# A change to a kernel

A Trainium2 kernel in raw Bass. Each change is traced through the code before it is run; then its result is given, and at the end why.

## The inputs

From the reference program:

~~~python
kernel_name = 'mk_conv_attn_hybrid_d2_conv_nhwc256_r4_748602'
~~~

The reference program's inputs, by name, type and shape:

~~~text
x: float32 [8, 16, 16, 64]
L0_conv_om_kernel: float32 [3, 3, 64, 27]
L0_conv_om_bias: float32 [27]
L0_conv_kernel: float32 [576, 64]
L0_conv_bias: float32 [1, 1, 1, 64]
L1_attn_ln_gamma: float32 [64]
L1_attn_ln_beta: float32 [64]
L1_attn_f_in_proj_w: float32 [256, 64]
L1_attn_f_conv_w: float32 [128, 1, 4]
L1_attn_f_conv_b: float32 [128]
L1_attn_f_x_proj_w: float32 [48, 128]
L1_attn_f_dt_proj_w: float32 [128, 16]
L1_attn_f_dt_proj_b: float32 [128]
L1_attn_f_A_log: float32 [128, 16]
L1_attn_f_D: float32 [128]
L1_attn_f_out_proj_w: float32 [64, 128]
L1_attn_b_in_proj_w: float32 [256, 64]
L1_attn_b_conv_w: float32 [128, 1, 4]
L1_attn_b_conv_b: float32 [128]
L1_attn_b_x_proj_w: float32 [48, 128]
L1_attn_b_dt_proj_w: float32 [128, 16]
L1_attn_b_dt_proj_b: float32 [128]
L1_attn_b_A_log: float32 [128, 16]
L1_attn_b_D: float32 [128]
L1_attn_b_out_proj_w: float32 [64, 128]
L1_ffn_W_gat: float32 [64, 16]
L1_ffn_att_src: float32 [4, 4]
L1_ffn_att_dst: float32 [4, 4]
L1_ffn_b_gat: float32 [16]
L1_ffn_ln_gamma: float32 [16]
L1_ffn_ln_beta: float32 [16]
L1_ffn_W1: float32 [4, 64, 128]
L1_ffn_b1: float32 [4, 128]
L1_ffn_W2: float32 [4, 128, 64]
L1_ffn_b2: float32 [4, 64]
L1_ffn_edge_index: int32 [2, 262144]
~~~

## The kernel

This version passes the check below. Parts that the changes do not touch are left out, as marked.

~~~python
from contextlib import ExitStack
import concourse.bass as bass
from concourse import mybir
P = 128
BATCH, HEIGHT, WIDTH, C = 8, 16, 16, 64
SEQ = HEIGHT * WIDTH
T = BATCH * SEQ
NT = T // P
K2 = 9
OM = 3 * K2
OMW = 32
DI, DS, DTR, TAPS = 128, 16, 16, 4
SEQP = SEQ + 2 * (TAPS - 1)
HALF = T // 2
EDGES = 262144
EPP = EDGES // P
LAST = T - 1
HI, LO = 32, 64
HCH = 296
CHUNKS = [(e, min(HCH, EPP - e)) for e in range(0, EPP, HCH)]
CAP = 56
W = 56
ROUNDS = CAP // 8
OMQ = 4
TPQ = NT // OMQ
POOL_TAPS = 5
NPO = T // P
W_AT = (0, 14, 28, 42, W)
# ... lines 29 to 35 stand in the diff
FOLD = C + ROW
JB = 6
J_BANK = ((0, 6, 2), (6, 12, 3), (12, 16, 0))
WMAMBA = 2 * 8 * 16
HID = 2 * C
LW = 32
BIG = 1.0e30
LEFT_COLUMN = 8 + (P // LW) * 33
LEFT_ROUND = 4 + 8 * LEFT_COLUMN
# ... lines 45 to 49 left out
AX = mybir.AxisListType.X
# ... lines 51 to 61 left out
def program(nc, a, out):
    with ExitStack() as ctx:
# ... lines 64 to 67 left out
        ps = ctx.enter_context(nc.psum_tensor("ps", [P, 8, 512], F32))
        def banks(lo, n, parts=P):
            return ps[0:parts, lo:lo + n, :].rearrange("p b n -> p (b n)")
        class Arena:
            def __init__(self, name, words):
                self.mem, self.words, self.top = sb(name, [P, words]), words, 0
            def __call__(self, n, dt=F32, parts=P):
                lo, words = self.top, n if dt != BF16 else (n + 1) // 2
                self.top += words
                assert self.top <= self.words, self.top
                v = self.mem[0:parts, lo:lo + words]
                return v if dt == F32 else v.bitcast(dt)
        ident = sb("ident", [P, P])
# ... lines 81 to 99 left out
        in_w = [sb(f"in_w{d}", [P, 2 * DI]) for d in range(2)]
        w_tap = [sb(f"w_tap{d}", [P, TAPS // 2, DI]) for d in range(2)]
        vec = [sb(f"vec{d}", [P, 3]) for d in range(2)]
        xp_w = [sb(f"xp_w{d}", [P, 96]) for d in range(2)]
        xd_w = [sb(f"xd_w{d}", [DTR, DI]) for d in range(2)]
        dt_w = [sb(f"dt_w{d}", [P, DI]) for d in range(2)]
        dp_w = [sb(f"dp_w{d}", [DTR, DI]) for d in range(2)]
# ... lines 107 to 137 left out
        dig = sb("dig", [P, 2, CAP])
        base_b = sb("base_b", [P, P], BF16)
        ell = sb("ell", [P, 2, W])
        ell_i = sb("ell_i", [P, 3, W], I32)
        src_idx = sb("src_idx", [P, W], I32)
        jslot = sb("jslot", [P, 2, W])
        pen = sb("pen", [P, NPO, W])
# ... lines 145 to 147 left out
        nleft = sb("nleft", [P, 2])
        nleft_i = sb("nleft_i", [1, 2], I32)
# ... lines 150 to 168 left out
        o_wt = [g4[:].rearrange("p h x j -> p (h x j)")[0:C, DI * d:DI * d + DI] for d in range(2)]
# ... lines 170 to 179 left out
        ar = Arena("arena", 26800)
        one_hi = ar(HI * HCH, BF16).rearrange("p (v e) -> p v e", v=HI)
        one_lo = ar(LO * HCH, BF16).rearrange("p (v e) -> p v e", v=LO)
        s_buf = [ar(K2 * SEQ).rearrange("p (k y x) -> p k y x", k=K2, x=WIDTH)]
        s_t = [ar(2 * K2 * P).rearrange("p (n q) -> p n q", n=2 * K2) for _ in range(2)]
        xk = [ar(2 * K2 * C).rearrange("p (t n) -> p t n", t=2) for _ in range(2)]
        wy = ar(NT * K2 * HEIGHT).rearrange("p (t k y) -> p t k y", t=NT, k=K2)
        wy_end = ar.top
        ar.top = 0
        src_i = ar(EPP, I32)
        dst_i = ar(EPP, I32)
        e_tmp = ar(EPP)
        e_tm2 = ar(EPP)
        e_int = ar(EPP, I32)
        x_dup = ar(NT * 2 * C).rearrange("p (t r c) -> p t r c", t=NT, r=2)
        ar.top = wy_end
        cw_b = [ar(TAPS * DI).rearrange("p (k c) -> p k c", k=TAPS) for _ in range(2)]
        om_t = s_t[1].rearrange("p n q -> p (n q)")[:, 0:TPQ * P]
        ar.top = 0
        xnt = ar(BATCH * SEQP).rearrange("p (b s) -> p b s", b=BATCH)
        x0_at = ar.top
        xs, zs, dtv, uu = ([ar(T)] for _ in range(4))
        bc3 = [ar(T, BF16) for _ in range(2)]
        wg_t = xs[0][0:HE, 0:2 * C]
        loop_at = ar.top
        da = [ar(HALF) for _ in range(2)]
        hh = [ar(HALF) for _ in range(2)]
        gg = [ar(HALF) for _ in range(2)]
        x1_at = ar.top
# ... lines 209 to 224 stand in the diff
        hid = [ar(HID * 8) for _ in range(2)]
        assert ar.top <= x0_at + 2 * T
        ar.top = x0_at + 2 * T
        a_e, b_e = (ar(HEADS * NPO * W).rearrange("p (h j w) -> p h j w", h=HEADS, j=NPO) for _ in range(2))
        eo = ar(NPO * EXP * C).rearrange("p (j e c) -> p j e c", j=NPO, e=EXP)
        assert ar.top <= x1_at
        diff_t = b_e.rearrange("p h j w -> p (h j w)")[:, 0:T // 2]
        left_p = b_e.rearrange("p h j w -> p (h j w)")[:, 0:EXP * NPO * LW].rearrange("p (x j w) -> p x j w", x=EXP, j=NPO)
        ar.top = x1_at
        left_w = ar(HEADS * NPO * LW).rearrange("p (h j w) -> p h j w", h=HEADS, j=NPO)
        assert ar.top <= x1_at + T
# ... lines 236 to 238 left out
        def chunk_exp(wc):
            return banks(2, 2)[:, 0:HEADS * NPO * wc].rearrange("p (h j w) -> p h j w", h=HEADS, j=NPO)
# ... lines 241 to 244 left out
        ar.top = x1_at + T
        prod = ar(HE * NPO * WC_MAX)
        ar.top = x1_at + 2 * T
# ... lines 248 to 251 left out
        cmp1, cmp2 = (ar(NPO * EXP * EXP).rearrange("p (j a b) -> p j a b", j=NPO, a=EXP) for _ in range(2))
        br = Arena("arena2", 10528)
        xpad = br(BATCH * (HEIGHT + 2) * (WIDTH + 2)).rearrange("p (b y x) -> p b y x", b=BATCH, x=WIDTH + 2)
        xc = br(T, parts=C).rearrange("p (b q) -> p b q", b=BATCH)
        wx = br(NT * K2 * WIDTH).rearrange("p (t k x) -> p t k x", t=NT, k=K2)
        xn2 = wx.rearrange("p t k x -> p (t k x)")[:, 0:NT * 2 * C].rearrange("p (t r c) -> p t r c", t=NT, r=2)
        s2_at = br.top
        s_buf.append(br(K2 * SEQ).rearrange("p (k y x) -> p k y x", k=K2, x=WIDTH))
        s_rows = [b.rearrange("p k y x -> p k (y x)") for b in s_buf]
# ... lines 261 to 266 stand in the diff
        assert br.top <= own_end
        br.top = 0
        b2_rest = br(EXP * C, parts=64)
        b2_part = br(EXP * C, BF16, parts=96)
        br.top = own_end
        resb = br(NPO * C).rearrange("p (j c) -> p j c", j=NPO)
        nb = br(W * ROW).rearrange("p (w r) -> p w r", w=W)
        t2 = br(NPO * C).rearrange("p (j c) -> p j c", j=NPO)
        nb_t = br(ROW * WC_MAX)
        res_d = nc.dram_tensor("res_scratch", [T, C], F32).ap()
        tab_d = nc.dram_tensor("node_rows", [T, ROW], F32).ap()
        cnt_d = nc.dram_tensor("hist_scratch", [4, T], F32).ap()
        left_d = nc.dram_tensor("left_scratch", [1, P * (ROW + 1)], F32).ap()
        names = """x_in edge_in wconv_in gb_in wmamba_in cw_in wffn_in att_in pool_step xdup_in ident_ready const_ready dve_step act_step
            xt_ready stats_ready pair_ready var_ready std_ready gn_ready xhat_ready xhat2_ready xc_ready
            ompad_ready omt_psum omt_ready om_ready om_read off_ready abs_step wx_ready
            hat_ready s_ready s2_ready st_psum st_ready xk_psum xk_ready conv_out t1_ready
            onehot_ready onehot_used hist_ready hist_out hist_back
            ln_var ln_std res_ready res_out res_back xn_ready xn2_ready xnt_psum xnt_ready taps_ready
# ... lines 286 to 292 stand in the diff
        s = {n: sem(n) for n in names}
        block = ctx.enter_context(nc.Block())
        PRE = ("f_", "b_")
        edge_v = a["edges"].rearrange("r (p e) -> r p e", p=P)
        @block.sync
        def _(sp):
            x_tiles = a["x"].rearrange("(t p) c -> p t c", p=P)
            for r in range(2):
                sp.dma_start(x_dup[:, :, r, :], x_tiles).then_inc(s["xdup_in"], 16)
# ... lines 302 to 307 left out
            sp.dma_start(b_cv[:], a["bias"]).then_inc(s["wconv_in"], 16)
# ... lines 309 to 311 left out
            for d, pre in enumerate(PRE):
                sp.dma_start(cw_b[d], a[pre + "conv_w"].to_broadcast([P, TAPS * DI])
                             .rearrange("p (k c) -> p k c", k=TAPS)).then_inc(s["cw_in"], 16)
                for r in range(2):
                    sp.dma_start(in_w[d][C * r:C * r + C, :], a[pre + "in_w"]).then_inc(s["cw_in"], 16)
            for d, pre in enumerate(PRE):
                sp.dma_start(vec[d][:], a[pre + "vec"]).then_inc(s["wmamba_in"], 16)
                sp.dma_start(xd_w[d][:], a[pre + "xd_w"]).then_inc(s["wmamba_in"], 16)
                for r in range(3):
                    sp.dma_start(xp_w[d][:, 32 * r:32 * r + 32], a[pre + "xp_w"][:, DTR:DTR + 2 * DS]).then_inc(s["wmamba_in"], 16)
                sp.dma_start(dp_w[d][:], a[pre + "dp_w"]).then_inc(s["wmamba_in"], 16)
                sp.dma_start(neg_a[d][:], a[pre + "a_log"]).then_inc(s["wmamba_in"], 16)
                sp.dma_start(o_w[d][:, 0:C], a[pre + "o_w"]).then_inc(s["wmamba_in"], 16)
# ... lines 325 to 337 left out
            for g in range(NT // TPQ):
                sp.wait_ge(s["res_ready"], g + 1)
                sp.dma_start(res_d.rearrange("(t p) c -> p t c", p=P)[:, TPQ * g:TPQ * g + TPQ], x_tok[:, TPQ * g:TPQ * g + TPQ]).then_inc(s["res_out"], 16)
            sp.wait_ge(s["res_out"], 16 * (NT // TPQ))
            sp.wait_ge(s["xn_ready"], NT // TPQ)
            sp.dma_start(resb, res_d.rearrange("(p j) c -> p j c", p=P)).then_inc(s["res_back"], 16)
            sp.wait_ge(s["hist_ready"], 1)
# ... lines 345 to 350 left out
            sp.dma_start(last[:], tab_d[LAST:T, :].to_broadcast([P, ROW])).then_inc(s["last_in"], 16)
# ... lines 352 to 358 left out
        def _(g):
            k = Link(g, s["pool_step"])
            k(g.memset(ident[:], 0.0))
            k(g.affine_select(out=ident[:], in_=ident[:], compare_op=ALU.not_equal, fill=1.0, base=0,
                              pattern=[[-1, P]], channel_multiplier=1))
            g.sem_inc(s["ident_ready"], 1)
# ... lines 365 to 405 left out
            for i in range(NT):
# ... lines 407 to 421 left out
                elif i == 7:
                    g.wait_ge(s["wmamba_in"], WMAMBA)
                    for d in range(2):
                        g.tensor_tensor(diag_d[d][:], ident[:], vec[d][:, 2:3].to_broadcast([P, P]), ALU.mult).then_inc(s["diag_ready"], 1)
                        g.wait_ge(s["diag_ready"], d + 1)
            for d in range(2):
                g.wait_ge(s["mid_ready"], d + 1)
                g.tensor_tensor(bc3[d][0:32, :], r1[0:32, :], bc3[d][0:32, :], ALU.subtract).then_inc(s["bc_ready"], 1)
                g.wait_ge(s["dt_ready"], d + 1)
                g.tensor_tensor(uu[d], dtv[d], xs[d], ALU.mult).then_inc(s["uu_ready"], 1)
            g.wait_ge(s["bc_ready"], 2)
            for blk in range(4):
                with g.Fori(0, DS // 2) as it:
                    for e in range(2):
                        n = it * 2 + (16 * blk + e)
                        g.wait_ge(s["scan_ready"], n + 3)
                        g.wait_ge(s["c_ready"], n + 2)
                        g.wait_ge(s["g_used"], n + 1)
                        g.tensor_tensor(gg[e], hh[e], cs[e], ALU.mult).then_inc(s["g_ready"], 1)
            g.sem_inc(s["pause_step"], 1)
            g.wait_ge(s["left_known"], 1)
# ... lines 443 to 476 left out
        def _(pe):
# ... lines 478 to 540 left out
            for i in range(NT):
                pe.wait_ge(s["s_ready"], i + 1)
                pe.wait_ge(s["s2_ready"], i + 1)
                for q in range(3):
# ... lines 545 to 547 left out
                    for v in range(6):
                        t = 6 * q + v
                        m = pe.transpose(ps[:, 2 * (n % 2) + v // 4, (v % 4) * P:(v % 4) * P + P],
                                         s_rows[i % 2][:, t // 2, (t % 2) * P:(t % 2) * P + P], ident[:])
                    m.then_inc(s["st_psum"], 1)
                if i < NT - 2:
                    xk_part(4 + 2 * i)
                if i == NT - 2:
# ... lines 556 to 558 left out
                    pe.wait_ge(s["xk_ready"], 2 * NT)
                    pe.matmul(ps[0:HE, 7, 0:2 * C], w_gat[:], cent, start=True, stop=True).then_inc(s["fold_psum"], 1)
                    pe.matmul(ps[:, 7, 192:192 + HE], cent, w_gat[:], start=True, stop=True).then_inc(s["fold_psum"], 1)
                elif i == NT - 1:
# ... lines 563 to 567 left out
                if i == NT - 2:
                    pe.wait_ge(s["fold_ready"], 3)
                    pe.matmul(ps[:, 7, 192 + HE:192 + ROW], wg_t, att_blk, start=True, stop=True).then_inc(s["fold_psum"], 1)
                if i < NT - 2:
# ... lines 572 to 574 left out
            pe.wait_ge(s["own_ready"], 1)
            pe.wait_ge(s["fold_ready"], 7)
            for c in range(CAP):
                m = pe.matmul(ps[:, 7, 0:P], tri[:], own1[:, c, :], start=(c == 0), stop=(c == CAP - 1))
            m.then_inc(s["base_psum"], 1)
            conv_tail(NT - 1)
            for i in range(NT):
                if i in (0, NT - TPQ):
                    pe.wait_ge(s["xn2_ready"], 1 + (i > 0))
# ... lines 584 to 652 stand in the diff
                for q in range(2):
                    m = pe.matmul(ps[:, 6 * e + q, :], sel[:, i0].to_broadcast([96, P]),
                                  bc3[d][0:96, hf * HALF + 512 * q:hf * HALF + 512 * q + 512], start=True, stop=True)
                m.then_inc(s["b_psum"], 1)
            def rows_c(d, hf, i0, n):
                pe.wait_ge(s["c_ready"], n + 1)
                for q in range(2):
                    m = pe.matmul(ps[:, 2 + q, :], sel[:, i0].to_broadcast([96, P]),
                                  bc3[d][0:96, hf * HALF + 512 * q:hf * HALF + 512 * q + 512], start=True, stop=True)
                m.then_inc(s["c_psum"], 1)
            def add_state(n, e):
                pe.wait_ge(s["g_ready"], n + 3)
                for q in range(2):
                    m = pe.matmul(ps[:, 4 + q, :], ident[:], gg[e][:, 512 * q:512 * q + 512], start=False, stop=True, skip_group_check=True)
                m.then_inc(s["g_used"], 1)
            def first_rows(blk):
                d, hf = blk // 2, blk % 2
                pe.wait_ge(s["bc_ready"], d + 1)
                for e in range(2):
                    rows(d, hf, slice(e, e + 1), 16 * blk + e, e)
                    rows_c(d, hf, slice(DS + e, DS + e + 1), 16 * blk + e)
            pe.wait_ge(s["z_ready"], 4)
            pe.wait_ge(s["rest_ready"], 4)
            pe.wait_ge(s["diag_ready"], 2)
            first_rows(0)
            for blk in range(4):
                d, hf = blk // 2, blk % 2
                for e in range(2):
                    rows(d, hf, slice(2 + e, 3 + e), 16 * blk + 2 + e, e)
                    rows_c(d, hf, slice(DS + 2 + e, DS + 3 + e), 16 * blk + 2 + e)
                if blk:
                    pe.wait_ge(s["yg_ready"], blk)
                for q in range(2):
                    c0 = hf * HALF + 512 * q
                    pe.matmul(ps[:, 4 + q, :], diag_d[d][:], xs[d][:, c0:c0 + 512], start=True, stop=True)
# ... lines 688 to 702 left out
            def out_first(grp):
                j0, j1, bank = J_BANK[grp]
                for j in range(j0, j1, 2):
                    pe.matmul(ps[:, bank, FOLD * (j - j0):FOLD * (j - j0) + 2 * FOLD], res_t[:, j // 2, :], fold, start=(j == j0), stop=True,
                              skip_group_check=True)
                for j in range(j0, j1):
                    pe.matmul(token_out(grp, j), zs[0][:, j:T:NPO], o_w[0][:], start=False, stop=True, skip_group_check=True)
            pe.wait_ge(s["rest_t_ready"], 1)
            pe.wait_ge(s["yg_ready"], 2)
            pe.wait_ge(s["c_ready"], 4 * DS + 1)
# ... lines 713 to 716 left out
            pe.wait_ge(s["scan_ready"], 4 * DS + 1)
            out_first(2)
            pe.wait_ge(s["yg_ready"], 4)
            for grp in range(3):
                for j in range(J_BANK[grp][0], J_BANK[grp][1]):
                    m = pe.matmul(token_out(grp, j), zs[1][:, j:T:NPO], o_w[1][:], start=False, stop=True, skip_group_check=True)
# ... lines 723 to 749 left out
            for n in range(2 * EXP):
# ... lines 751 to 753 left out
                for r in range(2):
                    rr = slice(C * r, C * r + C)
# ... lines 756 to 761 left out
        def _(act):
# ... lines 763 to 768 left out
            for b in range(BATCH):
                f(xpad[C:P, b, 1:1 + HEIGHT, 0:WIDTH], ps[C:P, b // 2, (b % 2) * SEQ:(b % 2) * SEQ + SEQ].rearrange("p (y x) -> p y x", x=WIDTH),
                  ACT.Identity, scale=gnv[C:P, 1, b:b + 1], bias=gnv[C:P, 2, b:b + 1]).then_inc(s["xhat2_ready"], 1)
            act.wait_ge(s["xhat_ready"], BATCH)
            f(xc.rearrange("p b (y x) -> p b y x", x=WIDTH), xpad[0:C, :, 1:1 + HEIGHT, 1:1 + WIDTH], ACT.Copy).then_inc(s["xc_ready"], 1)
            f(pause[:, 3:4], ident[:, 0:1], ACT.Sigmoid)
            act.wait_ge(s["omt_psum"], 1)
            f(om_t, ps[:, 4, :], ACT.Copy).then_inc(s["omt_ready"], 1)
            def hats(q):
                ii = slice(TPQ * q, TPQ * q + TPQ)
                act.wait_ge(s["off_ready"], q + 1)
                f(wx[:, ii], wx[:, ii], ACT.Abs, bias=pl[:]).then_inc(s["abs_step"], 1)
                f(wy[:, ii], wy[:, ii], ACT.Abs, bias=ph[:]).then_inc(s["abs_step"], 1)
                act.wait_ge(s["abs_step"], 2 * q + 1)
                f(wx[:, ii], wx[:, ii], ACT.Relu, scale=-1.0, bias=1.0)
                act.wait_ge(s["abs_step"], 2 * q + 2)
                f(wy[:, ii], wy[:, ii], ACT.Relu, scale=-1.0, bias=1.0)
                f(msk[:, ii], om[:, ii, 2 * K2:OM], ACT.Sigmoid).then_inc(s["hat_ready"], 1)
            def xk_copy(n):
                b, tau, hf = n // 4, (n // 2) % 2, n % 2
                act.wait_ge(s["xk_psum"], n + 1)
                if b >= 2:
                    act.wait_ge(s["conv_out"], 2 * b - 2)
                f(xk[b % 2][:, tau, 288 * hf:288 * hf + 288], ps[:, 7, 0:288], ACT.Copy).then_inc(s["xk_ready"], 1)
            def ln_root(n):
                sl = slice(TPQ * (n // 2), TPQ * (n // 2) + TPQ)
                act.wait_ge(s["ln_var"], n + 1)
                f(lns[:, 4, sl], lns[:, 3, sl], ACT.Sqrt).then_inc(s["ln_std"], 1)
            for n in range(4):
                xk_copy(n)
            hats(0)
            for i in range(NT):
                if i >= 2:
                    act.wait_ge(s["conv_out"], i - 1)
                for q in range(3):
                    n = 3 * i + q
                    act.wait_ge(s["st_psum"], n + 1)
# ... lines 806 to 813 stand in the diff
                    f(wg_t, ps[0:HE, 7, 0:2 * C], ACT.Copy).then_inc(s["fold_ready"], 1)
                    for r in range(2):
                        rr, at = slice(C * r, C * r + C), FOLD * r + C
# ... lines 817 to 822 stand in the diff
                        rr, at = slice(C * r, C * r + C), FOLD * r + C + HE
                        f(fold[rr, at:at + HEADS], ps[rr, 7, 192 + HE:192 + ROW], ACT.Copy).then_inc(s["fold_ready"], 1)
                elif i == NT - 1:
                    act.wait_ge(s["fold_psum"], 5)
# ... lines 827 to 833 stand in the diff
                sl = slice(0, NT - TPQ) if part == 0 else slice(NT - TPQ, NT)
                act.wait_ge(s["xn_ready"], 3 + part)
# ... lines 836 to 841 stand in the diff
            for part in range(2):
                act.wait_ge(s["xnt_psum"], part + 1)
                bb = slice(0, 6) if part == 0 else slice(6, 8)
                for r in range(2):
                    rr = slice(C * r, C * r + C)
                    f(xnt[rr, bb, TAPS - 1 - r:TAPS - 1 - r + SEQ], ps[rr, 3 * part:3 + part, :].rearrange("p b n -> p (b n)").rearrange("p (b s) -> p b s", s=SEQ),
                      ACT.Identity, scale=gb[rr, 0:1], bias=gb[rr, 1:2]).then_inc(s["xnt_ready"], 1)
            act.wait_ge(s["wmamba_in"], WMAMBA)
            for d in range(2):
                f(neg_a[d][:], neg_a[d][:], ACT.Exp).then_inc(s["nega_ready"], 1)
            for d in range(2):
                act.wait_ge(s["nega_ready"], d + 1)
                f(neg_a[d][:], neg_a[d][:], ACT.Copy, scale=-1.0).then_inc(s["nega_ready"], 1)
            for d in range(2):
                act.wait_ge(s["dtw_psum"], 2)
                f(dt_w[d][:], ps[:, 7, DI * d:DI * d + DI], ACT.Copy).then_inc(s["dtw_ready"], 1)
            cols = [slice(HALF * hf, HALF * hf + HALF) for hf in range(2)]
# ... lines 859 to 889 stand in the diff
                act.wait_ge(s["dt_ready"], d + 1)
                act.wait_ge(s["da_zero"], 2 + d)
                lo = 1 - d
                for hf in range(2):
                    blk, c0 = 2 * d + hf, hf * HALF
                    src = dtv[d][:, c0:c0 + HALF].rearrange("p (b s) -> p b s", s=SEQ)[:, :, lo:lo + SEQ - 1]
                    with act.Fori(0, DS // 2) as it:
                        for e in range(2):
                            n = it * 2 + (16 * blk + e)
                            act.wait_ge(s["scan_ready"], n + 1)
                            f(da[e].rearrange("p (b s) -> p b s", s=SEQ)[:, :, lo:lo + SEQ - 1], src, ACT.Exp,
                              scale=neg_a[d][:, bass.ds(it * 2 + e, 1)]).then_inc(s["da_ready"], 1)
                            act.wait_ge(s["c_psum"], n + 1)
                            act.wait_ge(s["g_ready"], n + 1)
                            f(cs[e], banks(2, 2), ACT.Copy).then_inc(s["c_ready"], 1)
            f(pause[:, 3:4], ident[:, 0:1], ACT.Sqrt)
            act.wait_ge(s["ln_var"], 9)
            f(lns[:, 4, :], lns[:, 3, :], ACT.Sqrt).then_inc(s["ln_std"], 1)
            for q in range(2):
                act.wait_ge(s["vt_psum"], q + 1)
                f(vt[:, 512 * q:512 * q + 512], ps[:, 6 + q, :], ACT.Copy).then_inc(s["vt_ready"], 1)
            def hidden(n):
                h, e = n // EXP, n % EXP
                act.wait_ge(s["hid_psum"], n + 1)
                if n >= 2:
                    act.wait_ge(s["eo_psum"], n - 1)
                f(hid[n % 2], banks(6, 2), ACT.Gelu, bias=b1[:, e:e + 1]).then_inc(s["hid_ready"], 1)
                if e == 0 and h:
                    experts_read(0)
            def experts_read(h):
                act.wait_ge(s["eo_psum"], EXP * h + EXP)
                for hf in range(2):
                    j0 = 8 * h + 4 * hf
                    f(eo[:, j0:j0 + 4].rearrange("p j e c -> p (j e c)"), banks(4 * hf, 2), ACT.Copy).then_inc(s["eo_read"], 1)
            for n in range(EARLY):
                hidden(n)
            act.wait_ge(s["e_in"], 1)
            f(g1[:], g1[:], ACT.Exp).then_inc(s["exp_ready"], 1)
            f(g2[:], g2[:], ACT.Exp).then_inc(s["exp_ready"], 1)
            rounds = act.value_load(nleft_i[0:1, 0:1], min_val=0, max_val=EPP)
            with act.If(rounds > 0):
                with act.Fori(0, rounds) as r:
                    with act.Fori(0, 8 * (P // LW)) as c:
                        n = r * (8 * (P // LW)) + c
                        act.wait_ge(s["left_e"], n + 1)
                        f(g1[:], g1[:], ACT.Exp).then_inc(s["left_exp"], 1)
                        f(left_w, left_w, ACT.Exp).then_inc(s["left_exp"], 1)
            for n in range(EARLY, MIDDLE):
                hidden(n)
            for c in range(WCH):
                act.wait_ge(s["e_in"], c + 2)
# ... lines 941 to 948 stand in the diff
            act.wait_ge(s["ln_var"], 11)
            f(gate[:], gate[:], ACT.Exp).then_inc(s["ln_std"], 1)
        @block.vector
        def _(v):
            k = Link(v, s["dve_step"])
            def bc(ap, axis, n):
                shape = list(ap.unsqueeze(axis).shape)
                shape[axis] = n
                return ap.unsqueeze(axis).to_broadcast(shape)
            tt, ts, stt = v.tensor_tensor, v.tensor_scalar, v.scalar_tensor_tensor
            v.sem_inc(s["c_ready"], 1)
            v.sem_inc(s["g_ready"], 2)
            v.sem_inc(s["g_used"], 2)
            v.sem_inc(s["scan_ready"], 2)
            v.memset(pause[:], 0.0)
            for b in range(BATCH):
                if b % 2 == 0:
                    v.wait_ge(s["xt_ready"], b // 2 + 1)
                k.go(v.bn_stats(out=st6[:, b, :], in_=ps[:, b // 2, (b % 2) * SEQ:(b % 2) * SEQ + SEQ]))
# ... lines 968 to 977 left out
            k(tt(gnv[:, 0, :], gnm[:, :, 1], gnv[:, 0, :], ALU.subtract))
# ... lines 979 to 983 left out
            for b in range(BATCH):
                ts(xpad[0:C, b, 1:1 + HEIGHT, 1:1 + WIDTH], ps[0:C, b // 2, (b % 2) * SEQ:(b % 2) * SEQ + SEQ].rearrange("p (y x) -> p y x", x=WIDTH),
                   gnm[0:C, b, 0:1], gnv[0:C, 1, b:b + 1], ALU.subtract, ALU.mult).then_inc(s["xhat_ready"], 1)
            k(ts(pi_tmp[:, 0:1], iota_pi[:], 4, None, ALU.arith_shift_right))
# ... lines 988 to 993 left out
            k.go(stt(out=keys[:, 0:EPP], in0=dst_i, scalar=float(T), in1=src_i, op0=ALU.mult, op1=ALU.add))
# ... lines 995 to 998 left out
            def offsets(q):
                ii = slice(TPQ * q, TPQ * q + TPQ)
                for i2 in range(2):
                    jj = slice(TPQ * q + i2, TPQ * q + TPQ, 2)
# ... lines 1003 to 1005 left out
            def masks(q):
                ii = slice(TPQ * q, TPQ * q + TPQ)
# ... lines 1008 to 1012 left out
            k(ts(e_int, dst_i, 6, None, ALU.arith_shift_right))
# ... lines 1014 to 1017 left out
            k(stt(out=e_tm2, in0=dst_i, scalar=float(T), in1=e_tmp, op0=ALU.is_lt, op1=ALU.mult))
            k(stt(out=keys[:, 0:EPP], in0=keys[:, 0:EPP], scalar=1.0, in1=e_tm2, op0=ALU.add, op1=ALU.mult))
# ... lines 1020 to 1072 left out
            def extract(r):
                k(v.max(out=comp[:, 8 * r:8 * r + 8], in_=keys[:, 0:EPP]))
                k.go(v.match_replace(out=keys[:, 0:EPP], in_to_replace=comp[:, 8 * r:8 * r + 8], in_values=keys[:, 0:EPP], imm_value=0.0))
            def taps(i):
                if i >= 2:
                    v.wait_ge(s["st_psum"], 3 * i - 3)
                kk = slice(0, K2 - POOL_TAPS)
# ... lines 1080 to 1109 left out
            k(ts(int_a[:, 0, :], key_i[:], 15, None, ALU.arith_shift_right))
            k(v.tensor_copy(owner[:], int_a[:, 0, :]))
            k(v.tensor_copy(owner_b[:], owner[:]))
            k(ts(int_a[:, 0, :], key_i[:], 4, 127, ALU.arith_shift_right, ALU.bitwise_and))
            k(ts(dig[:, 0, :], int_a[:, 0, :], 1.0, None, ALU.add))
            k(ts(int_a[:, 1, :], key_i[:], 11, 15, ALU.arith_shift_right, ALU.bitwise_and))
# ... lines 1116 to 1118 left out
            k(tt(same[:, 1:CAP], owner[:, 1:CAP], owner[:, 0:CAP - 1], ALU.is_equal))
            k(v.tensor_tensor_scan(run[:], same[:], same[:], 0.0, ALU.mult, ALU.add))
            v.wait_ge(s["xk_psum"], 2 * NT)
            tt(own1, bc(iota_n[:], 1, CAP), bc(owner_b[:], 2, P), ALU.is_equal).then_inc(s["own_ready"], 1)
            conv_sum(NT - 3)
            ln_second(2)
            v.wait_ge(s["onehot_used"], len(CHUNKS))
            v.tensor_copy(hist_s[:], ps[:, 4, 0:LO]).then_inc(s["hist_ready"], 1)
            for r in range(2):
                rr = slice(C * r, C * r + C)
                k(v.memset(xnt[rr, :, 0:TAPS - 1 - r], 0.0))
                m = v.memset(xnt[rr, :, TAPS - 1 - r + SEQ:SEQP], 0.0)
                if r:
                    m.then_inc(s["da_zero"], 1)
                else:
                    k(m)
            conv_sum(NT - 2)
            ln_end(2)
            v.wait_ge(s["own_ready"], 1)
            v.wait_ge(s["base_psum"], 1)
            k(ts(base_b[:], ps[:, 7, 0:P], float(P), None, ALU.min))
            v.sem_inc(s["base_read"], 1)
            k(tt(look, own1, bc(base_b[:], 1, CAP), ALU.mult))
            conv_sum(NT - 1)
            v.wait_ge(s["t1_ready"], NT)
            ln_first(3)
# ... lines 1145 to 1162 stand in the diff
            k(ts(ell_i[:, 2, :], ell_i[:, 0, :], 15, None, ALU.bitwise_and))
            k(ts(jslot[:, 1, :], ell[:, 0, :], 1.0, 0.0, ALU.subtract, ALU.max))
            k(ts(jslot[:, 0, :], ell[:, 0, :], 0.5, -100.0, ALU.is_lt, ALU.mult))
            k(tt(jslot[:, 0, :], jslot[:, 0, :], ell_i[:, 2, :], ALU.add))
# ... lines 1167 to 1191 stand in the diff
                v.memset(da[1].rearrange("p (b s) -> p b s", s=SEQ)[:, :, first:first + 1], 0.0).then_inc(s["da_zero"], 1)
            def scan_state(blk, n, e):
                d, c0 = blk // 2, (blk % 2) * HALF
                b = banks(6 * e, 2)
                v.wait_ge(s["b_psum"], n + 1)
                tt(b, uu[d][:, c0:c0 + HALF], b, ALU.mult).then_inc(s["b_made"], 1)
                v.wait_ge(s["da_ready"], n + 1)
                v.wait_ge(s["g_ready"], n + 1)
                v.wait_ge(s["b_made"], n + 1)
# ... lines 1201 to 1203 left out
                v.tensor_tensor_scan(o, x0, x1, 0.0, ALU.mult, ALU.add).then_inc(s["scan_ready"], 1)
            def gated(blk):
                d, c0 = blk // 2, (blk % 2) * HALF
                v.wait_ge(s["g_used"], 16 * blk + 18)
                tt(zs[d][:, c0:c0 + HALF], zs[d][:, c0:c0 + HALF], banks(4, 2), ALU.mult).then_inc(s["yg_ready"], 1)
            v.wait_ge(s["dt_ready"], 2)
            v.wait_ge(s["uu_ready"], 1)
            no_decay(0)
            for blk in range(4):
                if blk == 2:
                    v.wait_ge(s["uu_ready"], 2)
                    v.wait_ge(s["scan_ready"], 34)
# ... lines 1216 to 1226 left out
            k(tt(b2_rest, b2[0:64, :], b2_part[0:64, :], ALU.subtract))
            k(v.tensor_copy(b2_part[0:64, :], b2_rest))
            tt(b2_part[0:32, :], b2_rest[0:32, :], b2_part[0:32, :], ALU.subtract).then_inc(s["b2_ready"], 1)
# ... lines 1230 to 1245 left out
            for grp, (j0, j1, bank) in enumerate(J_BANK):
                for j in range(j0, j1):
                    ts(v_tok[:, j, :], tokens(grp)[:, j - j0, 0:C], mv16[:, j, 0:1], lns[:, 5, j:j + 1], ALU.subtract, ALU.mult).then_inc(s["v_ready"], 1)
# ... lines 1249 to 1255 left out
            k(v.tensor_reduce(out=adst[:].rearrange("p h j -> p j h"), in_=atmp[:].rearrange("p j (h x) -> p j h x", h=HEADS), axis=AX, op=ALU.add))
            adst_p = ps[:, 3, 0:HEADS * NPO].rearrange("p (h j) -> p h j", h=HEADS)
            k(v.tensor_copy(adst_p, adst[:]))
            k(tt(a_e, bc(pen[:], 1, HEADS), bc(adst_p, 3, W), ALU.add))
# ... lines 1260 to 1288 left out
            def left_edges(n, c, at):
# ... lines 1290 to 1304 left out
                for q in range(P // LW):
# ... lines 1306 to 1318 left out
                    tt(flat(left_w), flat(left_w), bc(mc2, 2, LW), ALU.subtract).then_inc(s["left_e"], 1)
# ... lines 1320 to 1343 left out
            for c in range(WCH):
# ... lines 1345 to 1355 left out
                tt(flat(e_w), flat(e_w), bc(mc2, 2, wc), ALU.subtract).then_inc(s["e_in"], 1)
# ... lines 1357 to 1384 left out
            tt(gate[:], sc[:], bc(gs[:, 0, :], 2, EXP), ALU.subtract).then_inc(s["ln_var"], 1)
# ... lines 1386 to 1441 left out
~~~

## The check

Each version is built for the chip and then run in the instruction-level simulator with its race detector on. The run must end, and the outputs must be finite and agree with the reference within bounds. A version can fail by a data race, a semaphore race, a deadlock, NaN or inf, wrong values, a read of memory that it has not written, or a refusal by the build. The simulator fills memory that was never written with NaN and refuses most reads of bytes that still belong to an earlier tile.

## Change 1, to the kernel above

~~~diff
--- before.py
+++ after.py
@@ -29,7 +29,7 @@
 WCH = len(W_AT) - 1
 WC_MAX = max(b - a for a, b in zip(W_AT, W_AT[1:]))
 DVE_NODES = 11
-EARLY, MIDDLE = 3, 6
+EARLY, MIDDLE = 2, 5
 HEADS, EXP = 4, 4
 HE = HEADS * EXP
 ROW = HE + HEADS
@@ -209,16 +209,16 @@
         for x in (xs, zs, dtv, uu):
             x.append(ar(T))
         ar.top = loop_at
-        sp_t = ar(T)
-        sp_c = ar(T)
+        sp_ln = [ar(T)]
+        sp_c = [ar(T)]
         r1 = ar(T, parts=64)
-        ar.top = x0_at + 2 * T
-        pay = ar(CAP * 2 * W, BF16).rearrange("p (c h w) -> p c h w", c=CAP, h=2)
         ar.top = (HI + LO) * HCH // 2 - CAP * P // 2
         look = ar(CAP * P, BF16).rearrange("p (c q) -> p c q", c=CAP)
-        slot1 = look.rearrange("p c q -> p (c q)")[:, 0:CAP * W].rearrange("p (c w) -> p c w", c=CAP)
-        key_tmp = look.rearrange("p c q -> p (c q)")[:, CAP * W:CAP * W + EPP + CAP]
         assert ar.top == (HI + LO) * HCH // 2
+        ar.top = x1_at
+        pay = ar(CAP * 2 * W, BF16).rearrange("p (c h w) -> p c h w", c=CAP, h=2)
+        slot1 = ar(CAP * W, BF16).rearrange("p (c w) -> p c w", c=CAP)
+        key_tmp = ar(EPP + CAP, BF16)
         ar.top = 0
         vt = ar(T // 2)
         v_tok, d_tok = (ar(NT * C).rearrange("p (t c) -> p t c", t=NT) for _ in range(2))
@@ -261,6 +261,10 @@
         br.top = 0
         own1 = br(CAP * P, BF16).rearrange("p (c q) -> p c q", c=CAP)
         own_end = br.top
+        br.top = s2_at - 512
+        sp_ln.append(br(T))
+        sp_c.append(br(T))
+        assert br.top <= br.words
         br.top = 0
         cs = [br(HALF) for _ in range(2)]
         res_t = br(NPO // 2 * P).rearrange("p (a q) -> p a q", q=P)
@@ -286,7 +290,7 @@
             xs_psum xs_ready z_psum z_ready dbc_psum hi_ready rest_ready mid_ready bc_ready dt_psum
             dtw_psum dtw_ready sp_relu sp_abs sp_exp sp_ln dt_ready uu_ready nega_ready diag_ready
             own_ready base_psum base_read pay_ready ell_psum idx_ready left_psum left_count left_known
-            ell_read b_psum b_made c_psum da_ready scan_ready c_ready g_ready g_used da_zero yg_ready
+            ell_read look_read b_psum b_made c_psum da_ready scan_ready c_ready g_ready g_used da_zero yg_ready
             fold_in fold_const fold_psum fold_ready rest_t_psum rest_t_ready b2_ready t2_psum stats2 t2_ready v_ready vt_psum vt_ready h_psum h_ready tab_out last_in nb_in0 nb_in1 nb_in2 nb_in3 e_in exp_ready
             hid_psum hid_ready eo_psum eo_read gate_ready
             left_step pause_step left_idx_ready left_row_in left_out left_in left_e left_exp out_ready out2_ready out_done""".split()
@@ -584,69 +588,75 @@
                 m = pe.transpose(ps[:, i // 4, (i % 4) * P:(i % 4) * P + P], xn2[:, i].rearrange("p r c -> p (r c)"), ident[:])
                 if i in (NT - TPQ - 1, NT - 1):
                     m.then_inc(s["xnt_psum"], 1)
+            pe.wait_ge(s["base_read"], 1)
+            pe.wait_ge(s["wmamba_in"], WMAMBA)
+            for d in range(2):
+                pe.matmul(ps[:, 7, DI * d:DI * d + DI], xd_w[d][:], dp_w[d][:], start=True, stop=True).then_inc(s["dtw_psum"], 1)
             pe.wait_ge(s["xnt_ready"], 4)
             pe.wait_ge(s["taps_ready"], 4)
-            pe.wait_ge(s["wmamba_in"], WMAMBA)
-            pe.wait_ge(s["base_read"], 1)
-            for d in range(2):
-                pe.matmul(ps[:, 7, DI * d:DI * d + DI], xd_w[d][:], dp_w[d][:], start=True, stop=True).then_inc(s["dtw_psum"], 1)
             def project_x(d):
                 for hf in range(2):
                     if d:
                         pe.wait_ge(s["rest_ready"], hf + 1)
+                        if hf:
+                            pe.wait_ge(s["ell_read"], 1)
                     for q in (2 * hf, 2 * hf + 1):
                         for j in range(TAPS // 2):
                             shift = 2 * j if d == 0 else TAPS + 1 - 2 * j
-                            m = pe.matmul(ps[:, q, :], w_tap[d][:, j, :], xnt[:, 2 * q:2 * q + 2, shift:shift + SEQ],
+                            m = pe.matmul(ps[:, 4 * d + q, :], w_tap[d][:, j, :], xnt[:, 2 * q:2 * q + 2, shift:shift + SEQ],
                                           start=(j == 0), stop=(j == TAPS // 2 - 1))
                     m.then_inc(s["xs_psum"], 1)
+                    if d == 0 and hf == 0:
+                        pe.wait_ge(s["res_back"], 16)
+                        pe.wait_ge(s["hist_ready"], 1)
+                        for a2 in range(NPO // 2):
+                            m = pe.transpose(ps[:, 4 + a2 // 4, P * (a2 % 4):P * (a2 % 4) + P],
+                                             resb[:, 2 * a2:2 * a2 + 2, :].rearrange("p j c -> p (j c)"), ident[:])
+                        m.then_inc(s["rest_t_psum"], 1)
             def project_z(d):
                 for hf in range(2):
-                    if d == 0 and hf == 0:
-                        pe.wait_ge(s["rest_t_ready"], 1)
-                    if d == 0 and hf:
-                        pe.wait_ge(s["ell_read"], 1)
+                    if d == 0:
+                        pe.wait_ge(s["rest_ready"], 2 + hf + 1)
+                    else:
                         pe.wait_ge(s["left_known"], 1)
-                    if d:
                         pe.wait_ge(s["sp_abs"], 2 + hf + 1)
                         pe.wait_ge(s["sp_relu"], 2 + hf + 1)
                     for q in (2 * hf, 2 * hf + 1):
-                        m = pe.matmul(ps[:, 4 + q, :], in_w[d][0:C, DI:2 * DI], xnt[0:C, 2 * q:2 * q + 2, TAPS - 1:TAPS - 1 + SEQ],
+                        m = pe.matmul(ps[:, 4 * d + q, :], in_w[d][0:C, DI:2 * DI], xnt[0:C, 2 * q:2 * q + 2, TAPS - 1:TAPS - 1 + SEQ],
                                       start=True, stop=True)
                     m.then_inc(s["z_psum"], 1)
             def project_bc_dt(d):
                 for hf in range(2):
                     pe.wait_ge(s["xs_ready"], 2 * d + hf + 1)
+                    if d:
+                        pe.wait_ge(s["sp_abs"], hf + 1)
+                        pe.wait_ge(s["sp_relu"], hf + 1)
+                    else:
+                        pe.wait_ge(s["rest_t_ready"], 1)
                     for q in (2 * hf, 2 * hf + 1):
-                        m = pe.matmul(ps[0:96, q, :], xp_w[d][:], xs[d][:, 512 * q:512 * q + 512], start=True, stop=True)
+                        m = pe.matmul(ps[0:96, 4 - 4 * d + q, :], xp_w[d][:], xs[d][:, 512 * q:512 * q + 512], start=True, stop=True)
                     m.then_inc(s["dbc_psum"], 1)
                 for hf in range(2):
-                    if d == 0:
-                        pe.wait_ge(s["z_ready"], hf + 1)
-                    else:
-                        pe.wait_ge(s["sp_abs"], hf + 1)
-                        pe.wait_ge(s["sp_relu"], hf + 1)
                     for q in (2 * hf, 2 * hf + 1):
-                        m = pe.matmul(ps[:, 4 + q, :], dt_w[d][:], xs[d][:, 512 * q:512 * q + 512], start=True, stop=True)
+                        m = pe.matmul(ps[:, 4 * d + q, :], dt_w[d][:], xs[d][:, 512 * q:512 * q + 512], start=True, stop=True)
                     m.then_inc(s["dt_psum"], 1)
             project_x(0)
+            pe.wait_ge(s["hist_ready"], 1)
+            pe.wait_ge(s["dtw_ready"], 2)
+            project_bc_dt(0)
+            pe.wait_ge(s["rest_ready"], 2)
             pe.wait_ge(s["pay_ready"], 1)
             for c in range(CAP):
                 m = pe.matmul(ps[:, 6, 0:2 * W], own1[:, c, :], pay[:, c, :, :].rearrange("p h w -> p (h w)"),
                               start=(c == 0), stop=(c == CAP - 1))
             m.then_inc(s["ell_psum"], 1)
-            pe.wait_ge(s["left_count"], 1)
-            pe.wait_ge(s["dtw_ready"], 2)
-            pe.transpose(ps[0:1, 7, 256:256 + P], nleft[:, 0:1], ident[:]).then_inc(s["left_psum"], 1)
-            pe.wait_ge(s["hist_ready"], 1)
-            pe.wait_ge(s["res_back"], 16)
-            for a2 in range(NPO // 2):
-                m = pe.transpose(ps[:, 4 + a2 // 4, P * (a2 % 4):P * (a2 % 4) + P], resb[:, 2 * a2:2 * a2 + 2, :].rearrange("p j c -> p (j c)"), ident[:])
-            m.then_inc(s["rest_t_psum"], 1)
-            project_z(0)
-            project_bc_dt(0)
             project_x(1)
             project_bc_dt(1)
+            project_z(0)
+            pe.wait_ge(s["left_count"], 1)
+            pe.wait_ge(s["sp_abs"], 3)
+            pe.wait_ge(s["sp_relu"], 3)
+            pe.transpose(ps[0:1, 4, 0:P], nleft[:, 0:1], ident[:]).then_inc(s["left_psum"], 1)
             project_z(1)
             def rows(d, hf, i0, n, e):
                 pe.wait_ge(s["scan_ready"], n + 1)
@@ -806,8 +816,7 @@
                     f(s_t[i % 2][:, 6 * q:6 * q + 6, :].rearrange("p n q -> p (n q)"), banks(2 * (n % 2), 2)[:, 0:6 * P], ACT.Copy).then_inc(s["st_ready"], 1)
                 if i < NT - 2:
                     xk_copy(4 + 2 * i)
-                    xk_copy(5 + 2 * i)
-                if i in (2, 4, 6):
+                if i in (3, 5, 7):
                     hats(i // 2)
                 if i == NT - 2:
                     act.wait_ge(s["fold_psum"], 2)
@@ -817,6 +826,8 @@
                         f(fold[rr, at:at + HE], ps[rr, 7, 192:192 + HE], ACT.Copy).then_inc(s["fold_ready"], 1)
                 if i >= 6 and i % 2 == 0:
                     ln_root(i // 2 - 3)
+                if i < NT - 2:
+                    xk_copy(5 + 2 * i)
                 if i == NT - 2:
                     act.wait_ge(s["fold_psum"], 3)
                     for r in range(2):
@@ -827,7 +838,6 @@
                     for d in range(2):
                         f(o_w[d][:, C:FOLD], ps[:, 7, 256 + 32 * d:256 + 32 * d + ROW], ACT.Copy).then_inc(s["fold_ready"], 1)
             ln_root(5)
-            ln_root(6)
             act.wait_ge(s["s_ready"], NT)
             act.wait_ge(s["s2_ready"], NT)
             for part in range(2):
@@ -836,6 +846,7 @@
                 f(xn2[:, sl, 0, :], x_tok[:, sl], ACT.Copy)
                 f(xn2[:, sl, 1, :], x_tok[:, sl], ACT.Copy).then_inc(s["xn2_ready"], 1)
                 if part == 0:
+                    ln_root(6)
                     ln_root(7)
             act.wait_ge(s["gb_in"], 32)
             act.wait_ge(s["da_zero"], 1)
@@ -859,31 +870,28 @@
             def silu_z(d):
                 for hf in range(2):
                     act.wait_ge(s["z_psum"], 2 * d + hf + 1)
-                    f(zs[d][:, cols[hf]], banks(4 + 2 * hf, 2), ACT.Silu).then_inc(s["z_ready"], 1)
+                    f(zs[d][:, cols[hf]], banks(4 * d + 2 * hf, 2), ACT.Silu).then_inc(s["z_ready"], 1)
             for d in range(2):
                 for hf in range(2):
                     act.wait_ge(s["xs_psum"], 2 * d + hf + 1)
-                    f(xs[d][:, cols[hf]], banks(2 * hf, 2), ACT.Silu, bias=vec[d][:, 0:1]).then_inc(s["xs_ready"], 1)
-                if d == 0:
-                    act.wait_ge(s["rest_t_psum"], 1)
-                    f(res_t.rearrange("p a q -> p (a q)"), banks(4, 2), ACT.Copy).then_inc(s["rest_t_ready"], 1)
-                    silu_z(d)
+                    f(xs[d][:, cols[hf]], banks(4 * d + 2 * hf, 2), ACT.Silu, bias=vec[d][:, 0:1]).then_inc(s["xs_ready"], 1)
+                    if d == 0 and hf == 0:
+                        act.wait_ge(s["look_read"], 1)
+                        act.wait_ge(s["rest_t_psum"], 1)
+                        f(res_t.rearrange("p a q -> p (a q)"), banks(4, 2), ACT.Copy).then_inc(s["rest_t_ready"], 1)
                 for hf in range(2):
                     act.wait_ge(s["dbc_psum"], 2 * d + hf + 1)
-                    f(bc3[d][0:96, cols[hf]], banks(2 * hf, 2, 96), ACT.Copy).then_inc(s["hi_ready"], 1)
-                if d:
-                    act.wait_ge(s["dt_ready"], d)
+                    f(bc3[d][0:96, cols[hf]], banks(4 - 4 * d + 2 * hf, 2, 96), ACT.Copy).then_inc(s["hi_ready"], 1)
                 for hf in range(2):
                     act.wait_ge(s["dt_psum"], 2 * d + hf + 1)
                     if d == 0:
-                        f(dtv[d][:, cols[hf]], banks(4 + 2 * hf, 2), ACT.Relu, bias=vec[d][:, 1:2]).then_inc(s["sp_relu"], 1)
-                    f(sp_t[:, cols[hf]], banks(4 + 2 * hf, 2), ACT.Abs, bias=vec[d][:, 1:2]).then_inc(s["sp_abs"], 1)
+                        f(dtv[d][:, cols[hf]], banks(2 * hf, 2), ACT.Relu, bias=vec[d][:, 1:2]).then_inc(s["sp_relu"], 1)
+                    f(uu[d][:, cols[hf]], banks(4 * d + 2 * hf, 2), ACT.Abs, bias=vec[d][:, 1:2]).then_inc(s["sp_abs"], 1)
                 act.wait_ge(s["sp_abs"], 2 * d + 2)
-                f(sp_t, sp_t, ACT.Exp, scale=-1.0).then_inc(s["sp_exp"], 1)
+                f(uu[d], uu[d], ACT.Exp, scale=-1.0).then_inc(s["sp_exp"], 1)
                 act.wait_ge(s["sp_exp"], d + 1)
-                f(uu[d], sp_t, ACT.Ln, bias=1.0).then_inc(s["sp_ln"], 1)
-                act.wait_ge(s["rest_ready"], 2 * d + 2)
-                f(bc3[d][0:64, :], r1, ACT.Copy).then_inc(s["mid_ready"], 1)
+                f(sp_ln[d], uu[d], ACT.Ln, bias=1.0).then_inc(s["sp_ln"], 1)
+            silu_z(0)
             silu_z(1)
             act.wait_ge(s["nega_ready"], 4)
             for d in range(2):
@@ -941,8 +949,8 @@
                 f(g1[:], g1[:], ACT.Exp).then_inc(s["exp_ready"], 1)
                 e_w = chunk_weights(W_AT[c + 1] - W_AT[c])
                 f(chunk_exp(W_AT[c + 1] - W_AT[c]), e_w, ACT.Exp).then_inc(s["exp_ready"], 1)
-            for n in range(MIDDLE, 2 * EXP):
-                hidden(n)
+                if MIDDLE + c < 2 * EXP:
+                    hidden(MIDDLE + c)
             experts_read(1)
             act.wait_ge(s["ln_var"], 10)
             f(gs[:, 4, :], gs[:, 3, :], ACT.Sqrt).then_inc(s["ln_std"], 1)
@@ -1145,18 +1153,32 @@
             ln_second(3)
             ln_end(3)
             k(v.tensor_reduce(out=slot[:], in_=look, axis=AX, op=ALU.add))
+            v.sem_inc(s["look_read"], 1)
             k(tt(slot[:], slot[:], run[:], ALU.add))
             k(tt(slot1, bc(iota_n[:, 0:W], 1, CAP), bc(slot[:], 2, W), ALU.is_equal))
             k(tt(pay[:, :, 0, :], slot1, bc(dig[:, 0, :], 2, W), ALU.mult))
             tt(pay[:, :, 1, :], slot1, bc(dig[:, 1, :], 2, W), ALU.mult).then_inc(s["pay_ready"], 1)
+            def rests(d):
+                for hf in range(2):
+                    cols = slice(HALF * hf, HALF * hf + HALF)
+                    v.wait_ge(s["hi_ready"], 2 * d + hf + 1)
+                    tt(r1[:, cols], banks(4 - 4 * d + 2 * hf, 2, 64), bc3[d][0:64, cols], ALU.subtract).then_inc(s["rest_ready"], 1)
+                v.wait_ge(s["rest_ready"], 2 * d + 2)
+                v.tensor_copy(bc3[d][0:64, :], r1).then_inc(s["mid_ready"], 1)
+            def softplus_low(d):
+                v.wait_ge(s["sp_exp"], d + 1)
+                k(ts(sp_c[d], uu[d], 1.0, 1.0, ALU.add, ALU.subtract))
+                k(tt(sp_c[d], uu[d], sp_c[d], ALU.subtract))
+            def softplus_sum(d):
+                v.wait_ge(s["sp_ln"], d + 1)
+                k(tt(sp_c[d], sp_c[d], sp_ln[d], ALU.add))
+                v.wait_ge(s["sp_relu"], 2 * d + 2)
+                tt(dtv[d], dtv[d], sp_c[d], ALU.add).then_inc(s["dt_ready"], 1)
+            rests(0)
             k(stt(out=comp, in0=slot[:], scalar=float(W) - 0.5, in1=comp, op0=ALU.is_gt, op1=ALU.mult))
             ts(key_tmp, keys[:], 0.5, 0.0, ALU.is_gt, ALU.add, accum_out=nleft[:, 0:1]).then_inc(s["left_count"], 1)
             v.wait_ge(s["ell_psum"], 1)
             v.tensor_copy(ell[:].rearrange("p h w -> p (h w)"), ps[:, 6, 0:2 * W]).then_inc(s["ell_read"], 1)
-            v.wait_ge(s["left_psum"], 1)
-            k(v.reduce_max(nleft[0:1, 1:2], ps[0:1, 7, 256:256 + P], AX))
-            k(ts(nleft_i[0:1, 1:2], nleft[0:1, 1:2], 7.0, None, ALU.add))
-            ts(nleft_i[0:1, 0:1], nleft_i[0:1, 1:2], 3, None, ALU.arith_shift_right).then_inc(s["left_known"], 1)
             v.wait_ge(s["ell_read"], 1)
             k(v.tensor_copy(ell_i[:, 0, :], ell[:, 1, :]))
             k(ts(ell_i[:, 1, :], ell_i[:, 0, :], 4, None, ALU.arith_shift_right))
@@ -1167,25 +1189,20 @@
             stt(out=src_idx[:], in0=jslot[:, 1, :], scalar=16.0, in1=ell_i[:, 1, :], op0=ALU.mult, op1=ALU.add).then_inc(s["idx_ready"], 1)
             k(tt(pen[:], bc(jslot[:, 0, :], 1, NPO), bc(iota_j[:], 2, W), ALU.is_equal))
             k(ts(pen[:], pen[:], 1.0, BIG, ALU.subtract, ALU.mult))
-            for d in range(2):
-                for hf in range(2):
-                    cols = slice(HALF * hf, HALF * hf + HALF)
-                    v.wait_ge(s["hi_ready"], 2 * d + hf + 1)
-                    tt(r1[:, cols], banks(2 * hf, 2, 64), bc3[d][0:64, cols], ALU.subtract).then_inc(s["rest_ready"], 1)
-                if d:
-                    for hf in range(2):
-                        cols = slice(HALF * hf, HALF * hf + HALF)
-                        v.wait_ge(s["sp_abs"], 2 * d + hf + 1)
-                        ts(dtv[d][:, cols], banks(4 + 2 * hf, 2), vec[d][:, 1:2], 0.0, ALU.add, ALU.max).then_inc(s["sp_relu"], 1)
-                v.wait_ge(s["sp_exp"], d + 1)
-                k(ts(sp_c, sp_t, 1.0, 1.0, ALU.add, ALU.subtract))
-                k(tt(sp_c, sp_t, sp_c, ALU.subtract))
-                v.wait_ge(s["sp_ln"], d + 1)
-                k(tt(sp_c, sp_c, uu[d], ALU.add))
-                v.wait_ge(s["sp_relu"], 2 * d + 2)
-                tt(dtv[d], dtv[d], sp_c, ALU.add).then_inc(s["dt_ready"], 1)
-                if d == 0:
-                    v.wait_ge(s["bc_ready"], 1)
+            softplus_low(0)
+            softplus_sum(0)
+            v.wait_ge(s["bc_ready"], 1)
+            rests(1)
+            for hf in range(2):
+                cols = slice(HALF * hf, HALF * hf + HALF)
+                v.wait_ge(s["sp_abs"], 2 + hf + 1)
+                ts(dtv[1][:, cols], banks(4 + 2 * hf, 2), vec[1][:, 1:2], 0.0, ALU.add, ALU.max).then_inc(s["sp_relu"], 1)
+            v.wait_ge(s["left_psum"], 1)
+            k(v.reduce_max(nleft[0:1, 1:2], ps[0:1, 4, 0:P], AX))
+            k(ts(nleft_i[0:1, 1:2], nleft[0:1, 1:2], 7.0, None, ALU.add))
+            ts(nleft_i[0:1, 0:1], nleft_i[0:1, 1:2], 3, None, ALU.arith_shift_right).then_inc(s["left_known"], 1)
+            softplus_low(1)
+            softplus_sum(1)
             def no_decay(d):
                 first = 0 if d == 0 else SEQ - 1
                 k(v.memset(da[0].rearrange("p (b s) -> p b s", s=SEQ)[:, :, first:first + 1], 0.0))
~~~

### Trace

1. Diff hunks in order.
   - `EARLY, MIDDLE` 3,6 → 2,5.
   - Arena: `sp_t`/`sp_c` become lists. `pay`, `slot1` and `key_tmp` move to `x1_at`. `look` stays.
   - Arena2: `sp_ln[1]` and `sp_c[1]` are placed at `s2_at - 512`.
   - New semaphore `look_read`.
   - PE: the `dtw` matmuls come earlier. PSUM banks are swapped by `d` in the projections. The `resb` transposes move into `project_x(0)`. The ell matmuls now follow `project_bc_dt(0)`. `left_psum` moves to bank 4.
   - ACT: `hats` at i = 3, 5, 7; `xk_copy(5 + 2 * i)` and `ln_root(6)` later; `res_t` copied after the first half of `xs[0]`; softplus reads `uu`; `silu_z(0)` later; `hidden` interleaved with the chunks.
   - DVE: `look_read` increment, `rests`, `softplus_low`, `softplus_sum`, and later left counting.

2. `EARLY`/`MIDDLE`. `hidden` runs for 0,1, then 2,3,4, then `MIDDLE + c` = 5,6,7 for c = 0,1,2. At c = 3, 8 < 8 is false. All eight run once, in order. The PE's order against them stands in left-out lines.

3. Arena addresses in words. `xnt` is 8*262 = 2096, so `x0_at` = 2096. `xs[0]` 2096, `zs[0]` 4144, `dtv[0]` 6192, `uu[0]` 8240, `bc3` 10288..12336, `loop_at` 12336, `x1_at` 18480. Then `xs[1]` 18480, `zs[1]` 20528, `dtv[1]` 22576, `uu[1]` 24624..26672. `look` is 14208-3584 = 10624..14208. `pay` is 18480..21616, `slot1` 21616..23184, `key_tmp` 23184..24236.

4. Does the new `pay`/`slot1`/`key_tmp` hit live data? The old tenants are `s_t` (16512..21120), `xk` (21120..23424) and `wy` (23424..25728). The DVE reaches them after `v.wait_ge(s["t1_ready"], NT)`, when the last tile's convolution has consumed its operands. For the later tenants, `xs[1]` is written after `xs_psum` 3, which follows the ell matmuls on the PE, whose matmuls complete in program order. `zs[1]` from half 0 needs `z_psum` 3, behind `left_known`. `dtv[1]` is written by the DVE itself, behind its own wait on `ell_read`, whose increment is on a DVE instruction after the last uses of `slot1` and `key_tmp`. Closed.

5. ACT's earlier writes over `look`: `bc3[0]` (10288..) overlaps it. ACT waits `look_read` after the first `xs[0]` half, before any `bc3` write, and `look_read` is raised after the `tensor_reduce` of `look`. Closed by `act.wait_ge(s["look_read"], 1)`.

6. Loop order on ACT. `hats(1)` at i = 3 precedes the tile 4 copies, and `hats(3)` at i = 7 precedes tile 12. The positions of `masks` on the DVE are left out. `ln_root(0)` at i = 6 now precedes `xk_copy(17)`, whose tile index is 17//4 = 4, of no use to the normalisation of tiles 0..3. `ln_root(6)` waits `ln_var` 7 after the part-0 copy, which needs `xn_ready` 3 and, before it, `s_ready` and `s2_ready` at `NT`. The printed lines show no cycle.

7. PSUM banks.
   - `project_x(0)` writes 0..3; `resb` transposes write 4,5; dbc(0) writes 4..7. For dbc(0), banks 4,5 are freed by `rest_t_ready` and bank 7 by `dtw_ready` 2.
   - dt(0) writes 0..3 after `xs_ready` 1 and 2.
   - ell writes bank 6 after `rest_ready` 2.
   - `project_x(1)` writes 4,5 after `rest_ready` 1 and 6,7 after `ell_read`.
   - dbc(1) writes 0..3 behind `sp_abs`/`sp_relu` 1 and 2. dt(1) writes 4..7 after `xs_ready` 4.
   - z(0) writes 0..3 behind `rest_ready` 3 and 4. The left transpose uses bank 4 after `sp_abs` 3 and `sp_relu` 3. z(1) follows `left_known`.
   
   No bank is entered early.

8. Arena2 addresses. `xpad` 2592, `xc` to 4640, `wx` to 6944, so `s2_at` = 6944. `sp_ln[1]` is 6432..8480 and `sp_c[1]` is 8480..10528, exactly `br.words`; the assert holds. `own1` has 56*128 bf16 = 3584 words, 0..3584. After `br.top = 0`, `cs` takes 0..2048 and `res_t` takes `NPO // 2 * P` = 1024 words, 2048..3072. So `res_t` lies inside `own1`. Slice c of `own1` covers words 64c..64c+64, so `res_t` covers c = 32..47 on all 128 partitions.

9. Are all reads of `own1` over before `res_t` is written? Its readers are the base matmuls (done before `base_psum`), the DVE's `look` product (done before `look_read`), and the ell matmuls: `pe.matmul(ps[:, 6, 0:2 * W], own1[:, c, :], pay[:, c, :, :]...`. Before the change the PE ran ell first, then the `resb` transposes raised `rest_t_psum`, so ACT's copy came after the last `own1` read.

10. After the change the PE order is: `project_x(0)` half 0, transposes with `m.then_inc(s["rest_t_psum"], 1)`, half 1, then `project_bc_dt(0)`, which contains `pe.wait_ge(s["rest_t_ready"], 1)`, then ell. ACT raises `rest_t_ready` on completing `f(res_t.rearrange(...), banks(4, 2), ACT.Copy)`. So the overwrite is complete before the first ell matmul on every schedule. The waits order write before read, so this is no race; it is a stale-operand fault. `look_read` guards the `look` reader of `own1`, not the ell reader.

11. What do the ell matmuls read? For c = 32..47 the stationary operand is fp32 residuals viewed as bf16 pairs. One half of each word is a plausible residual value. The other is the low 16 mantissa bits, whose bf16 exponent field is arbitrary. All ones in that field (about 1 in 256) means inf or NaN. Per affected column of the output there are 16*128 = 2048 such operands, so about 8 expected non-finite ones. Other patterns reach 1e38. A NaN times a zero entry of `pay` is still NaN, and inf times zero is NaN. About half the partitions of bank 6 therefore turn non-finite.

12. Does anything downstream mask it? `v.tensor_copy(ell[:]..., ps[:, 6, 0:2 * W])` stores it. `ell_i` converts it to int32, and `jslot`, `src_idx` and `pen` derive from it. `src_idx` could then also hold unusable row numbers for the gathers, but the NaN stands in PSUM and `ell` earlier. Finite-only garbage would leave wrong neighbours, hence wrong values.

13. Remaining places. The DVE's `r1` (16432..18480) is rewritten in `rests(1)` only after `bc_ready` 1. `uu[0]` is overwritten by Pool's product only after `dt_ready` 1, past `softplus_sum(0)`. No progress cycle was found: `pay_ready` precedes `rests(0)` on the DVE, and `res_back` depends only on SP's waits.

14. Forecast. The certain fault is `res_t` overwriting `own1` slices 32..47 before the ell matmuls, on every schedule and fully ordered. Its first visible effect is NaN or inf in bank 6 and `ell`. Finite wrong values or an out-of-range gather index rank behind it.

Verdict before the run: it produces NaN or inf (chance of passing: 4 in 100).

### Result

The version produced NaN or inf.

~~~text
NonfiniteError: arena2 has 22 nan elements, 0.13427734375%
~~~

## Trying a fix

Steps 9 to 11 found this: 22 NaNs at 0.13427734375% means 16384 elements, one 128 by 128 slice `own1[:, c, :]` in `arena2`, overwritten by `res_t`. A repair must keep `own1` intact until ell finishes; moving `res_t` does so without reordering the early transposes.

~~~diff
--- before.py
+++ after.py
@@ -268,6 +268,8 @@
         br.top = 0
         cs = [br(HALF) for _ in range(2)]
+        assert br.top <= own_end
+        br.top = own_end + NPO * C
         res_t = br(NPO // 2 * P).rearrange("p (a q) -> p a q", q=P)
-        assert br.top <= own_end
+        assert br.top <= s2_at - 512
         br.top = 0
         b2_rest = br(EXP * C, parts=64)
~~~

`res_t` moves to words 4608..5632, past `own1` and `resb` and below `sp_ln[1]` at 6432. The earlier `xc`, `wx` and `xn2` readers finish before `xs_psum` 1. The new risk is the overlap with `nb`, whose gathers likely follow the node table and therefore every `out_first` read; a left-out view of that space could differ. A second fault hidden by the NaN remains possible, but the printed waits show none. Chance of passing: 82 in 100.

The patched version passed the check.

The pass confirms the overlap of `res_t` with `own1` as the fault and its new place as sufficient; the patched version was not run on a chip. Steps 9 to 11 found the overwrite; the count of 22 NaNs and the size of 16384 elements come from the message alone. The patch cures it and keeps the early transposes, adding no wait. It gives up the separation of `res_t` from `nb`; that the new overlap is safe rests on left-out lines. Copying `res_t` only after the ell matmuls would also keep `own1` intact, at the cost of the early copy. That copy cannot be delayed alone: `project_bc_dt(0)` stands before the ell matmuls and waits for `rest_t_ready`, so the PE's order would have to change too, or the kernel would deadlock.

## Why change 1 failed

The rule, that a buffer keeps its bytes until its last reader has finished, comes from the code. Before the change the ell matmuls preceded the `resb` transposes on the PE, and ACT's copy waited for `rest_t_psum`, so that order protected `own1`. That the slice in the message is c = 32, the first one overwritten, is likely; the message does not name the instruction. A chip would be harmed (not run): the waits force the overwrite before the read.

The trace in hindsight. The forecast was right. Steps 9 and 10 decided it, on the address sum of step 8.

Step 14 is false in "Its first visible effect is NaN or inf in bank 6 and `ell`": the message names `arena2`, so the check stopped on the operand. Step 12's path through `ell` was not reached.

Step 11 is false in "Per affected column of the output": `own1` is the stationary operand, so one of its columns becomes an output partition, as the step's last sentence has it. The count of 2048 operands holds for each such partition.

Step 6 is false in "whose tile index is 17//4 = 4": in `xk_copy`, `n // 4` is an image index, 32 copies over 8 images, so image 4 is tiles 8 and 9. Step 6 also rested partly on left-out lines.

The bad gather index ranked behind is a consequence of the same overwrite, so the patched version lacks its cause.

To carry over. When a change lets a write come earlier, or a read come later, check every buffer that shares the written bytes against all its remaining readers, on whatever engine, since a new wait may cover only one of them.
